# A change to a kernel

A Trainium2 kernel in raw Bass. Each change is traced through the code before it is run; then its result is given, and at the end why.

## The inputs

The reference program's inputs, by name, type and shape:

~~~text
x: float32 [3125, 128]
src: int32 [50000]
dst: int32 [50000]
edge_attr_32: float32 [50000, 32]
L0_gnn_W1: float32 [512, 128]
L0_gnn_b1: float32 [512]
L0_gnn_W2: float32 [128, 512]
L0_gnn_b2: float32 [128]
L1_gnn_epsilon: float32 [1]
L1_gnn_We: float32 [32, 128]
L1_gnn_be: float32 [128]
L1_gnn_W1: float32 [128, 128]
L1_gnn_b1: float32 [128]
L1_gnn_g1: float32 [128]
L1_gnn_beta1: float32 [128]
L1_gnn_W2: float32 [128, 128]
L1_gnn_b2: float32 [128]
L1_gnn_g2: float32 [128]
L1_gnn_beta2: float32 [128]
L2_gnn_W1: float32 [128, 128]
L2_gnn_b1: float32 [128]
L2_gnn_W2: float32 [128, 128]
L2_gnn_b2: float32 [128]
L3_gnn_Mw: float32 [3, 128, 256]
L3_gnn_Mb: float32 [3, 128]
L3_gnn_Uw: float32 [3, 128, 1664]
L3_gnn_Ub: float32 [3, 128]
L3_gnn_bn_g: float32 [3, 128]
L3_gnn_bn_b: float32 [3, 128]
L3_gnn_mix_w: float32 [3, 128, 128]
L3_gnn_mix_b: float32 [3, 128]
L3_gnn_ln_g: float32 [3, 128]
L3_gnn_ln_b: float32 [3, 128]
~~~

## The kernel

This version passes the check below. Parts that the changes do not touch are left out, as marked.

~~~python
from contextlib import ExitStack
import numpy as np
import concourse.bass as bass
from concourse import mybir
F32 = mybir.dt.float32
BF16 = mybir.dt.bfloat16
F16 = mybir.dt.float16
I32 = mybir.dt.int32
ALU = mybir.AluOpType
ACT = mybir.ActivationFunctionType
AX = mybir.AxisListType
RMAX = bass.bass_isa.ReduceOp.max
ds = bass.ds
P = 128
N = 3125
E = 50000
D = 128
NB = -(-N // P)
NP = NB * P
# ... lines 20 to 23 left out
NW = NP // WD
KEYS = NB * WD
LAYERS = 3
GB = 5
NG = NB // GB
# ... lines 29 to 32 left out
CB = 512
NCB = -(-NP // CB)
# ... lines 35 to 37 left out
TC = 4
EC = 9
ET = 3
EG = -(-(-(-E // P)) // EC)
NT = -(-(-(-E // P)) // ET)
EL = -(-E // P) - EC * (EG - 1)
ETURNS = [NB // 3, (EG - 2 - 3 * (NB // 3)) // 3]
assert EG - 2 == 3 * sum(ETURNS) and -(-E // P) <= TC * P
# ... lines 46 to 52 stand in the diff
Q = 4
GT = -(-T // Q)
RING = 4
PAIRS = -(-NB // 2)
FINISHED = {2: 7 * NB, 3: 9 * NB, 4: 11 * NB}
def cols_of(g):
    return range(Q * g, min(T, Q * g + Q))
def loads_before(layer, slot):
# ... lines 61 to 70 left out
WEIGHTS = {
    "L0_W1T": [P, HID], "L0_b1": [P, HC], "L0_W2T": [P, HC, D],
    "L1_W1": [P, D], "L1_W2": [P, D], "L1_cols": [P, 7],
    "L2_W1": [P, D], "L2_W2": [P, D],
# ... lines 75 to 81 left out
def gnn_kernel(nc, ins, out):
    at_part = [nc.dram_tensor(f"at_part{i}", [NB, P, NB * P], BF16, kind="Internal").ap() for i in range(2)]
    a_dram = nc.dram_tensor("a_dram", [NP, D], F32, kind="Internal").ap()
    x3_dram = nc.dram_tensor("x3_dram", [P, NB, D], F32, kind="Internal").ap()
    scan_dram = nc.dram_tensor("scan_dram", [EP + 1, 2 * D], F32, kind="Internal").ap()
    sel_dram = nc.dram_tensor("sel_dram", [P, NP], F32, kind="Internal").ap()
    sums_dram = nc.dram_tensor("sums_dram", [EP + 1, D], F32, kind="Internal").ap()
    with ExitStack() as ctx:
        def sb(name, shape, dt):
            return ctx.enter_context(nc.sbuf_tensor(name, shape, dt))
        def sem(name):
            return ctx.enter_context(nc.semaphore(name))
        psum = ctx.enter_context(nc.psum_tensor("psum", [P, 8 * 512], F32))
        identity = sb("identity", [P, P], F32)
# ... lines 96 to 107 left out
        weights = {name: sb("w_" + name, shape, F32) for name, shape in WEIGHTS.items()}
# ... lines 109 to 119 left out
        stats = sb("stats", [P, NB, 6], F32)
        mv = sb("mv", [P, NB, 2], F32)
        rstd = sb("rstd", [P, NB], F32)
        std = sb("std", [P, NB], F32)
        cstats = sb("cstats", [P, 7, 6], F32)
        cmv = sb("cmv", [P, 2], F32)
        cstd = sb("cstd", [P, 1], F32)
        cscale = sb("cscale", [P, 1], F32)
# ... lines 128 to 133 stand in the diff
        def sbb(name, shape, dt):
            return bctx.enter_context(nc.sbuf_tensor(name, shape, dt))
        line_ones = sbb("line_ones", [P, LT], F32)
        places = sbb("places", [P, LT], F32)
        turn_of = sbb("turn_of", [P, LT], F32)
        upto = sbb("upto", [P, P], F32)
        window_ends = sbb("window_ends", [P, 2], F32)
        lane = sbb("lane", [P, 1], F32)
# ... lines 142 to 176 left out
        sums = sbb("sums", [P, NW], F32)
# ... lines 178 to 184 left out
        row_below = sbb("row_below", [P, NP], F16)
# ... lines 186 to 194 left out
        hs = sb("hs", [P, NB, 6, D], BF16)
        slab = [sb(f"slab{i}", [P, NB * P], BF16) for i in range(3)]
        slab_rest = sb("slab_rest", [P, NB * P], BF16)
        agg = sb("agg", [P, NB, D], F32)
        g = sb("g", [P, NB, D], F32)
        ft = sb("ft", [P, NP], F32)
        ft2 = sb("ft2", [P, NP], F32)
        turned = sb("turned", [P, 2, 4 * D], F32)
# ... lines 203 to 234 left out
        s_dve = sem("s_dve")
# ... lines 236 to 288 left out
        s_hi = sem("s_hi")
        s_r1 = sem("s_r1")
        s_mid = sem("s_mid")
# ... lines 292 to 298 left out
        s_trc = sem("s_trc")
        s_mm = sem("s_mm")
        s_res = sem("s_res")
# ... lines 302 to 309 left out
        s_mixed = sem("s_mixed")
        s_leak = sem("s_leak")
        s_rstd = sem("s_rstd")
        s_leaked = sem("s_leaked")
        s_added = sem("s_added")
        s_norm = sem("s_norm")
        s_hid = sem("s_hid")
        s_hidr = sem("s_hidr")
# ... lines 318 to 323 stand in the diff
        s_merged = sem("s_merged")
        s_y = sem("s_y")
        s_e = sem("s_e")
        s_grp = sem("s_grp")
        s_bu = sem("s_bu")
        s_ab = sem("s_ab")
        s_a_out = sem("s_a_out")
        s_gat = [sem(f"s_gat{i}") for i in range(RING)]
# ... lines 332 to 365 left out
        def bank(i):
            return psum[:, i * 512:(i + 1) * 512]
# ... lines 368 to 377 left out
        def turned_at(b):
            return turned[:, b % 3 // 2, b % 3 % 2 * P:b % 3 % 2 * P + P]
        def beside_edges(eng, c, body, group, normal=None, unroll=False, opening=None):
# ... lines 381 to 416 left out
        def _(sp):
# ... lines 418 to 422 left out
            for name in ONCE:
                sp.dma_start(weights[name][:], ins["in_" + name]).then_inc(s_w, 16)
# ... lines 425 to 613 left out
        def _(dve):
            made = [0]
            def step(ins_):
                made[0] += 1
                ins_.then_inc(s_dve, 1)
                dve.wait_ge(s_dve, made[0])
# ... lines 620 to 666 left out
            for c in range(TC):
                last = V.tensor_scalar(pick[:, c, :], tile_at[:], lane[:, 0:1], float(c * P), ALU.subtract,
# ... lines 669 to 716 left out
            groups_done = [0]
            def by_groups(op):
                for b in range(NB):
                    ins_ = op(b)
                    if b % GB == GB - 1:
                        ins_.then_inc(s_group, 1)
                groups_done[0] += NG
                dve.wait_ge(s_group, groups_done[0])
                dve.sem_inc(s_rows, 1)
            def split(n, source, at):
                for i in range(NG):
                    group = slice(GB * i, GB * i + GB)
                    dve.wait_ge(s_hi, NG * n + (i + 1))
                    V.tensor_tensor(agg[:, group, :], source[:, group, :], hs[:, group, at, :],
                                    ALU.subtract).then_inc(s_r1, 1)
                for i in range(NG):
                    group = slice(GB * i, GB * i + GB)
                    dve.wait_ge(s_mid, NG * n + (i + 1))
                    V.tensor_tensor(hs[:, group, at + 2, :], agg[:, group, :], hs[:, group, at + 1, :],
                                    ALU.subtract).then_inc(s_hs, 1)
                dve.wait_ge(s_hs, NG * n + NG)
# ... lines 738 to 750 left out
            def normal_rows(i, part, n=3):
                now = slice(3 * i, 3 * i + n)
                if part == 3:
                    dve.wait_ge(s_fin, 4 * (3 * i + n) + finished[0])
                    for k in range(n):
                        last = V.bn_aggr(row(mv, 3 * i + k), row(stats, 3 * i + k))
                    last.then_inc(s_ln_stats, 1)
                elif part == 0:
                    dve.wait_ge(s_ln_std, i + 1)
                    V.reciprocal(rstd[:, now], std[:, now]).then_inc(s_ln_rstd, 1)
                    dve.wait_ge(s_ln_rstd, i + 1)
                    for k in range(n):
                        last = V.tensor_scalar(row(x, 3 * i + k), row(agg, 3 * i + k), row(mv, 3 * i + k)[:, 0:1],
                                               rstd[:, ds(3 * i + k, 1)], ALU.subtract, ALU.mult)
                    last.then_inc(s_ln_x, 1)
                elif part == 1:
                    dve.wait_ge(s_ln_hi, i + 1)
                    V.tensor_tensor(agg[:, now, :], x[:, now, :], hs[:, now, 3, :], ALU.subtract).then_inc(s_ln_rest, 1)
                else:
                    dve.wait_ge(s_ln_mid, i + 1)
                    V.tensor_tensor(hs[:, now, 5, :], agg[:, now, :], hs[:, now, 4, :], ALU.subtract).then_inc(s_ln_lo, 1)
# ... lines 772 to 775 left out
            def gather_sums(c, *finish, behind=None, late=0):
                def take(b, slot, turn):
                    dve.wait_ge(s_spmm, NB * c + b + 4)
                    V.tensor_reduce(row(agg, b), bank(slot)[:, 0:3 * D].rearrange("p (s f) -> p f s", s=3),
                                    AX.X, ALU.add).then_inc(s_agg, 1)
                    dve.wait_ge(s_agg, NB * c + b + 4)
                    for j, next_step in enumerate(finish):
                        if j:
                            dve.wait_ge(s_fin, len(finish) * b + (finished[0] + j))
                        next_step(b, row(agg, b)).then_inc(s_fin, 1)
                if c == 0:
                    beside_edges(dve, c, take, edge_chain)
                elif c == 1:
# ... lines 789 to 805 left out
            def layer_norm(source, stds):
                if source is not None:
                    for b in range(NB):
                        last = V.bn_stats(stats[:, b, :], source[:, b, :])
                    step(last)
                for b in range(NB):
                    last = V.bn_aggr(mv[:, b, :], stats[:, b, :])
                last.then_inc(s_rows, 1)
                dve.wait_ge(s_std, stds)
                step(V.reciprocal(rstd[:], std[:]))
            def normalized(target, source):
                return lambda b: V.tensor_scalar(target[:, b, :], source[:, b, :], mv[:, b, 0:1], rstd[:, b:b + 1],
# ... lines 818 to 829 stand in the diff
                    dve.wait_ge(s_mm, base + (b + 1))
                    take(b, bank(4 + b % 2)).then_inc(s_res, 1)
            step(V.tensor_scalar(d_self[:], deg[:], 1.0, None, ALU.add))
            V.tensor_scalar(some[:], deg[:], 0.5, None, ALU.is_ge).then_inc(s_rows, 1)
            cols, rows3 = weights["L1_cols"], weights["rows"]
            dve.wait_ge(s_w, 16 * (1 + len(ONCE)))
            V.tensor_scalar(one_eps[:], cols[:, 6:7], 1.0, None, ALU.add)
            V.tensor_tensor(std[:], end_f[:], deg[:], ALU.subtract)
# ... lines 838 to 841 left out
            step(V.scalar_tensor_tensor(std[:], pk[:], float(T), std[:], ALU.mult, ALU.subtract))
            V.scalar_tensor_tensor(pk[:], std[:], 0.5, pk[:], ALU.is_ge, ALU.mult)
# ... lines 844 to 846 left out
            dve.wait_ge(s_std, 1)
            step(V.tensor_scalar(log4[:], log4[:], 0.25, None, ALU.mult))
            V.reciprocal(inv4[:], log4[:])
            V.reciprocal(rdeg[:], d_self[:])
            step(V.reciprocal(dinv[:], root[:]))
# ... lines 852 to 858 left out
            by_groups(lambda b: V.tensor_scalar(g[:, b, :], x[:, b, :], dinv[:, b:b + 1], None, ALU.mult))
            split(0, g, 0)
            gather_sums(0, plus(g), times(dinv),
                        lambda b, rows: V.tensor_scalar(ft2[:, ds(b * P, P)], iota_p[:], pk[:, ds(b, 1)], None,
                                                        ALU.is_equal))
            dve.sem_inc(s_sel, 1)
            dve.sem_inc(s_rows, 1)
            results(0, NB, lambda b, ps: V.tensor_scalar(g[:, b, :], ps[:, 0:D], dinv[:, b:b + 1], None, ALU.mult))
            dve.wait_ge(s_res, NB)
            dve.sem_inc(s_rows, 1)
            split(1, g, 0)
            gather_sums(1, plus(g),
                        lambda b, rows: V.scalar_tensor_tensor(rows, rows, dinv[:, ds(b, 1)], rows3[:, 0, :],
                                                               ALU.mult, ALU.add),
                        lambda b, rows: V.scalar_tensor_tensor(rows, rows, 0.0, row(x, b), ALU.max, ALU.add),
                        lambda b, rows: V.bn_stats(row(stats, b), rows))
            dve.sem_inc(s_rows, 2)
            dve.wait_ge(s_eends, 16 * NB)
            def result_of(base, r, take):
                dve.wait_ge(s_mm, base + (r + 1))
                take(r, bank(3 + r % 3)[:, P:2 * P]).then_inc(s_res, 1)
                dve.wait_ge(s_res, base + (r + 1))
            def first_hidden(b):
                r = b - 3
                if r >= 0:
                    result_of(NB, r, lambda r, ps: V.tensor_scalar(blk(ft, r), ps, cols[:, 0:1], None, ALU.add))
                    if r % (CB // P) == CB // P - 1 or r == NB - 1:
                        ins_ = chunk_stats(ft, r // (CB // P))
                        if r == NB - 1:
                            step(ins_)
            gather_sums(2, plus(edge_sum),
                        lambda b, rows: V.scalar_tensor_tensor(rows, row(x, b), one_eps[:, 0:1], rows,
                                                               ALU.mult, ALU.add),
                        behind=first_hidden, late=3)
# ... lines 893 to 920 stand in the diff
                if 0 <= r < NB:
                    dve.wait_ge(s_ln_hi, ahead + r + 1)
                    V.tensor_tensor(agg[:, r, :], g[:, r, :], hs[:, r, 3, :], ALU.subtract).then_inc(s_ln_rest, 1)
                r = b - 5
                if 0 <= r < NB:
                    dve.wait_ge(s_ln_mid, ahead + r + 1)
                    V.tensor_tensor(hs[:, r, 5, :], agg[:, r, :], hs[:, r, 4, :], ALU.subtract).then_inc(s_ln_lo, 1)
            gather_sums(3, plus(x), times(rdeg), behind=leaky_and_split, late=5)
            dve.wait_ge(s_ln_lo, ahead + NB)
            dve.sem_inc(s_r1, NG)
            dve.sem_inc(s_hs, NG)
            dve.sem_inc(s_rows, 2)
# ... lines 933 to 939 stand in the diff
                r = b - 4
                if 0 <= r < NB:
                    dve.wait_ge(s_ln_std, ahead + r + 1)
                    step(V.reciprocal(rstd[:, r:r + 1], std[:, r:r + 1]))
                    V.tensor_scalar(x[:, r, :], agg[:, r, :], mv[:, r, 0:1], rstd[:, r:r + 1], ALU.subtract,
                                    ALU.mult).then_inc(s_ln_x, 1)
            gather_sums(4, plus(g), times(rdeg), behind=layer_out, late=4)
            dve.wait_ge(s_ln_x, ahead + 2 * NB)
            dve.sem_inc(s_rows, 3)
            lrows, lcols = weights["L3_rows"], weights["L3_cols"]
            def take_g(l, i):
                dve.wait_ge(s_gm, NG * l + i + 1)
                at = 2048 + 1024 * (i % 2)
                V.tensor_copy(flat(g)[:, GB * D * i:GB * D * (i + 1)], psum[:, at:at + GB * D]).then_inc(s_g, 1)
# ... lines 954 to 965 left out
            for l in range(LAYERS):
# ... lines 967 to 972 left out
                V.tensor_copy(cstats[:, 0, 0:1], dinv[:, 0:1]).then_inc(s_rows, 1)
                V.tensor_tensor(ft[:], flat(g), flat(g), ALU.mult).then_inc(s_rows, 1)
                dve.wait_ge(s_rows, told(2))
                split(2 * l + 4, g, 0)
                split(2 * l + 5, ft[:].rearrange("p (b f) -> p b f", b=NB), 3)
                dve.wait_ge(s_lw, 16 * len(LATER) * l + 16 * len(LATER))
                dve.wait_ge(s_ab, NB * l + NB)
                def both_sums(b, odd):
                    n = NB * l + b
                    dve.wait_ge(s_spmm, n + (NB * 5 + 4))
                    for k in range(2):
                        last = V.tensor_reduce(var_tmp[:, k, :], bank(2 + 2 * odd + k)[:, 0:3 * D].rearrange(
                            "p (s f) -> p f s", s=3), AX.X, ALU.add)
                    last.then_inc(s_agg, 1)
                def variances(b):
# ... lines 988 to 990 left out
                    V.tensor_tensor(var_tmp[:, 1, :], var_tmp[:, 1, :], ft[:, ds(b * D, D)], ALU.add).then_inc(s_var, 1)
# ... lines 992 to 997 left out
                    V.tensor_tensor(var_tmp[:, 3, :], var_tmp[:, 1, :], var_tmp[:, 2, :], ALU.subtract).then_inc(
# ... lines 999 to 1002 left out
                def take_part(b):
                    n = NB * l + b
                    u0 = ft2[:, ds(b * D, D)]
                    ps = bank(7)
                    dve.wait_ge(s_vmm, n + 2)
                    V.tensor_tensor(row(edge_sum, b), row(edge_sum, b), lrows[:, 0, :], ALU.add)
                    V.scalar_tensor_tensor(u0, ps[:, D:2 * D], log4[:, ds(b, 1)], u0, ALU.mult, ALU.add).then_inc(
# ... lines 1010 to 1014 left out
                    V.tensor_tensor(u0, ps[:, 0:D], u0, ALU.add).then_inc(s_take, 1)
                    dve.wait_ge(s_take, 3 * n + 6)
                    V.tensor_tensor(u0, u0, lrows[:, 1, :], ALU.add).then_inc(s_vu, 1)
                def columns(turn, k):
# ... lines 1019 to 1026 left out
                    for j in range(n):
# ... lines 1028 to 1039 left out
                        V.scalar_tensor_tensor(at[:, D:2 * D], before[:, D:2 * D], mark, rows,
                                               ALU.subtract, ALU.min).then_inc(s_run, 1)
# ... lines 1042 to 1066 left out
                for e, (first_op, then_op) in enumerate(((ALU.add, ALU.max), (ALU.add, ALU.min))):
                    last = V.tensor_tensor_scan(carry_t[:, e, 1:P + 1], mask_turn[:, e, :], bank(0)[:, e * P:(e + 1) * P],
# ... lines 1069 to 1086 left out
                for i in range(PAIRS):
                    at = slice(2 * i, min(NB, 2 * i + 2))
                    ps = bank(2 + i % 4).rearrange("p (b s f) -> p b s f", b=2, s=2)[:, 0:at.stop - at.start]
# ... lines 1090 to 1095 left out
                for b in range(NB):
# ... lines 1097 to 1101 left out
                    ps = bank(2 + b % 2)
# ... lines 1103 to 1108 left out
                    if b >= 3 and (b - 3) % (CB // P) == CB // P - 1:
                        dve.wait_ge(s_act, NB * l + (b - 2))
                        last = chunk_stats(flat(edge_sum), (b - 3) // (CB // P))
                dve.wait_ge(s_act, NB * l + NB)
                for i in range((NB - 3) // (CB // P), NCB):
                    last = chunk_stats(flat(edge_sum), i)
# ... lines 1115 to 1133 left out
                for j in range(NCB):
                    at = slice(4 * j, min(NB, 4 * j + 4))
                    rows, ps = agg[:, at, :], bank(j)[:, 0:(at.stop - at.start) * D].rearrange("p (b f) -> p b f", f=D)
# ... lines 1137 to 1141 left out
                for b in range(NB):
                    last = V.bn_aggr(mv[:, b, :], stats[:, b, :])
# ... lines 1144 to 1174 left out
        def _(act):
            A = nc.scalar
# ... lines 1177 to 1189 left out
            with act.Fori(0, NB) as b:
                for h in range(2):
# ... lines 1192 to 1204 left out
                    if h == 0:
# ... lines 1206 to 1208 left out
                        for k in range(2):
                            last = A.activation(below[:, k, :], rows, ACT.Relu, bias=node[:, k, ds(b, 1)], scale=-1.0,
# ... lines 1211 to 1216 left out
            def split(n, source, at, groups=None, between=None):
                for i in range(NG):
                    group = slice(GB * i, GB * i + GB)
                    if groups is not None:
                        act.wait_ge(s_group, groups + (i + 1))
                    A.copy(hs[:, group, at, :], source[:, group, :]).then_inc(s_hi, 1)
                    if between:
                        between()
                for i in range(NG):
                    group = slice(GB * i, GB * i + GB)
                    act.wait_ge(s_r1, NG * n + (i + 1))
                    A.copy(hs[:, group, at + 1, :], agg[:, group, :]).then_inc(s_mid, 1)
                    if between:
                        between()
            def turned_blocks(trs, trcs, mms, width):
                for b in range(NB):
                    act.wait_ge(s_tr, trs + (b + 1))
                    if b >= 2:
                        act.wait_ge(s_mm, mms + (b - 1))
                    A.copy(turned[:, b % 2, 0:width], bank(b % 2)[:, 0:width]).then_inc(s_trc, 1)
            def edge_features(e, slot, use, n):
# ... lines 1238 to 1241 left out
                for q in range(-(-n // ET)):
# ... lines 1243 to 1245 left out
                    A.activation(esum[:, slot, ET * q:ET * q + m, :].rearrange("p j f -> p (j f)"),
                                 bank(5 + q)[:, 0:m * D], ACT.Relu).then_inc(s_ef, 1)
# ... lines 1248 to 1251 left out
            def root_of(rows, target, source, e):
                act.wait_ge(s_rows, rows)
                A.activation(target, source, ACT.Sqrt, bias=eps[:, e:e + 1]).then_inc(s_std, 1)
            act.wait_ge(s_flag, 2)
            act.dma_start(scan_dram[EP:EP + 1, :], far_row[:]).then_inc(s_far, 16)
            act.wait_ge(s_rows, 1)
            A.activation(log4[:], d_self[:], ACT.Ln, bias=ones[:, 0:1])
            A.activation(root[:], d_self[:], ACT.Sqrt).then_inc(s_std, 1)
            split(0, g, 0, groups=0)
            beside_edges(act, 0, None, edge_features)
            cols = weights["L1_cols"]
            for i in range(NB + 1):
                if i < NB:
# ... lines 1265 to 1267 left out
                    A.copy(turned[:, i % 2, 0:D], bank(i % 2)[:, 0:D]).then_inc(s_trc, 1)
                if i >= 1:
                    b = i - 1
                    act.wait_ge(s_hid, b + 1)
                    if b >= 2:
                        act.wait_ge(s_mm, b - 1)
                    for k in range(HC):
                        last = A.activation(hidden[:, b % 2, k, :], bank(2 + b % 2)[:, k * P:(k + 1) * P], ACT.Relu,
                                            bias=weights["L0_b1"][:, k:k + 1])
                    last.then_inc(s_hidr, 1)
            act.wait_ge(s_rows, 4)
            sel_groups = [0]
            def copy_sel():
                i = sel_groups[0]
                if i < NG:
                    act.wait_ge(s_sel_turned, i + 1)
                    at = 1024 * (i % 2)
                    A.copy(ft[:, GB * P * i:GB * P * (i + 1)], psum[:, at:at + GB * P]).then_inc(s_sel_copy, 1)
                sel_groups[0] += 1
            def normal_rows(i, part, n=3):
                now = ds(3 * i, n)
                if part == 0:
                    act.wait_ge(s_ln_stats, i + 1)
                    A.activation(std[:, now], mv[:, now, 1:2].rearrange("p b s -> p (b s)"), ACT.Sqrt,
                                 bias=eps[:, 0:1]).then_inc(s_ln_std, 1)
                    act.wait_ge(s_ln_x, i + 1)
                    A.copy(hs[:, now, 3, :], x[:, now, :]).then_inc(s_ln_hi, 1)
                elif part == 1:
                    act.wait_ge(s_ln_rest, i + 1)
                    A.copy(hs[:, now, 4, :], agg[:, now, :]).then_inc(s_ln_mid, 1)
            split(1, g, 0, between=copy_sel)
            beside_edges(act, 1, None, edge_features, normal_rows)
            act.wait_ge(s_eback, 1)
            A.copy(ecarry[:], bank(7)[:, 0:P]).then_inc(s_ecarry, 1)
            for part in range(2):
                normal_rows(NB // 3, part, 1)
            act.sem_inc(s_std, 1)
            def sel_block(b, slot, turn):
                act.wait_ge(s_prime, 1)
                act.wait_ge(s_spmm, NB * 2 + b + 1)
                A.copy(hidden[:, 0, slot, :], ft[:, ds(b * P, P)]).then_inc(s_sel_now, 1)
            def copy_turned(b, trs, mms):
                act.wait_ge(s_tr, trs + (b + 1))
                if b >= 3:
                    act.wait_ge(s_mm, mms + (b - 2))
                A.copy(turned_at(b), bank(3 + b % 3)[:, 0:P]).then_inc(s_trc, 1)
            act.wait_ge(s_sel_copy, NG)
            for i in range(NB + 2):
                if i < NB:
                    sel_block(i, i % 3, i // 3)
                if i >= 2:
                    copy_turned(i - 2, NB, NB)
            root_of(8, cstd[:], cmv[:, 1:2], 0)
            act.wait_ge(s_rows, 9)
            for i in range(7):
                c = slice(i * 512, min(NP, (i + 1) * 512))
# ... lines 1324 to 1340 stand in the diff
                    A.copy(hs[:, r, 3, :], g[:, r, :]).then_inc(s_ln_hi, 1)
                r = i - 3
                if r >= 0:
                    act.wait_ge(s_ln_rest, ahead + r + 1)
                    A.copy(hs[:, r, 4, :], agg[:, r, :]).then_inc(s_ln_mid, 1)
            act.sem_inc(s_hi, NG)
# ... lines 1347 to 1353 stand in the diff
                    A.activation(std[:, r:r + 1], mv[:, r, 1:2], ACT.Sqrt, bias=eps[:, 0:1]).then_inc(s_ln_std, 1)
            act.sem_inc(s_std, 1)
            def copy_xt(l, i):
                act.wait_ge(s_xt, NG * l + i + 1)
                at = 1024 * (i % 2)
                A.copy(ft2[:, GB * P * i:GB * P * (i + 1)], psum[:, at:at + GB * P]).then_inc(s_xc, 1)
            for i in range(NG):
                copy_xt(0, i)
            for l in range(LAYERS):
                def told(k):
                    return V_LAYER * l + V_X3 + k
                mms = NB * l + MM3
                taken, turns = [0], [0]
                def take_bu():
                    turns[0] += 1
                    while taken[0] < NB and taken[0] * 4 * NG < turns[0] * NB:
                        b = taken[0]
                        act.wait_ge(s_bu, NB * l + (b + 1))
                        A.copy(edge_sum[:, b, :], bank(6 + b % 2)[:, 0:D])
                        A.copy(ft2[:, b * P:(b + 1) * P], bank(6 + b % 2)[:, D:2 * D]).then_inc(s_ab, 1)
                        taken[0] += 1
                act.wait_ge(s_rows, told(1))
                split(2 * l + 4, g, 0, between=take_bu)
                act.wait_ge(s_rows, told(2))
                split(2 * l + 5, ft[:].rearrange("p (b f) -> p b f", b=NB), 3, between=take_bu)
                assert taken[0] == NB
                def deviations(b):
# ... lines 1381 to 1383 left out
                    A.activation(std_now[:], var_now[:], ACT.Sqrt, bias=eps[:, 1:2]).then_inc(s_std_now, 1)
                def var_turned(b):
# ... lines 1386 to 1390 left out
                    A.copy(vturned[:], bank(6)[:, 0:2 * D]).then_inc(s_vturned, 1)
# ... lines 1392 to 1395 left out
                A.copy(carry[:], bank(1)[:, 0:2 * D]).then_inc(s_carry, 1)
                deviations(NB - 1)
                var_turned(NB - 1)
                for i in range(NB + 2):
                    if i < NB:
                        act.wait_ge(s_tr, NB * l + (4 * NB + i + 1))
                        if i >= 2:
                            act.wait_ge(s_mm, mms + (i - 1))
                        A.copy(turned[:, i % 2, 0:2 * D], bank(i % 2)[:, 0:2 * D]).then_inc(s_trc, 1)
                    if i >= 2:
                        b = i - 2
                        act.wait_ge(s_ut, NB * l + (b + 3))
                        A.mul(edge_sum[:, b, :], bank(4 + b % 2)[:, 0:D], float(np.sqrt(np.float32(1.0 / N)))).then_inc(
                            s_act, 1)
                root_of(told(3), cstd[:], cmv[:, 1:2], 0)
                for j in range(NCB):
                    at = slice(4 * j, min(NB, 4 * j + 4))
                    act.wait_ge(s_mixed, NCB * l + j + 1)
                    A.mul(agg[:, at, :], bank(j)[:, 0:(at.stop - at.start) * D].rearrange("p (b f) -> p b f", f=D),
# ... lines 1415 to 1418 left out
                def normalize(i):
                    for b in range(GB * i, GB * i + GB):
                        last = A.activation(agg[:, b, :], agg[:, b, :], ACT.Identity, bias=minus_mean[:, b:b + 1],
                                            scale=rstd[:, b:b + 1])
                    last.then_inc(s_norm, 1)
# ... lines 1424 to 1437 left out
        def _(pe):
            T_ = nc.tensor
# ... lines 1440 to 1448 left out
            def tables(k, lo, hi):
                pe.wait_ge(s_picks, 1)
                for c in range(TC):
                    mm = T_.matmul(bank(4 + k)[:, 0:hi - lo], keys[:, c, :], pick[:, c, lo:hi], start=(c == 0),
                                   stop=(c == TC - 1))
                mm.then_inc(s_keys, 1)
# ... lines 1455 to 1462 left out
            for b in range(NB):
                mm = T_.matmul(bank(0)[:, b:b + 1], row_below[:, b * P:(b + 1) * P], one16[:], start=True, stop=True)
# ... lines 1465 to 1474 left out
            def tiles(m, h, start):
                for j in range(TW):
                    pe.wait_ge(s_prime, 1)
                    pe.wait_ge(s_oh, TW * m + (j + 1))
                    for lo, hi in chunks:
                        mm = T_.matmul(psum[:, 2048 * h + lo:2048 * h + hi], onehot_lane[:, j, :], onehot_key[:, j, lo:hi],
                                       start=(start and j == 0), stop=False, skip_group_check=True)
                    mm.then_inc(s_tile, 1)
            def without_first_part(b, h):
# ... lines 1484 to 1486 left out
                for lo, hi in chunks:
                    mm = T_.matmul(psum[:, 2048 * (1 - h) + lo:2048 * (1 - h) + hi], minus_one[:],
# ... lines 1489 to 1513 left out
            def sums(c, n):
                flag = pe.value_load(overflow[0:1, 0:1], min_val=0, max_val=1)
                def one(b, slot, turn, halves=None):
                    pe.wait_ge(s_slab[slot], 16 * (SLABS[slot] * c + turn) + 16)
                    pe.wait_ge(s_agg, NB * c + b + 1)
                    count_products(pe, [bank(slot)], [3 if c in (2, 4) else 0], slab[slot], range(NB - 1), flag, c, b,
                                   slot, halves)
                def first():
                    one(0, 0, 0, n)
                return one, first
            def count_products(pe, banks, ats, counts, ks, flag, c, b, slot=0, halves=None):
# ... lines 1525 to 1534 left out
                with pe.If(flag > 0):
                    pe.wait_ge(s_prime, 1)
                    pe.wait_ge(s_slab_rest, 16 * (NB * c + b) + 16)
                    for k in range(NB):
                        for ps, at in zip(banks, ats):
                            mm = T_.matmul(ps[:, 0:3 * D], slab_rest[:, k * P:(k + 1) * P],
# ... lines 1541 to 1549 left out
                for ps, at in zip(banks, ats):
                    mm = T_.matmul(ps[:, 0:3 * D], counts[:, k * P:(k + 1) * P],
                                  hs[:, k, at:at + 3, :].rearrange("p s f -> p (s f)"), start=False, stop=True,
                                  skip_group_check=True)
                mm.then_inc(s_spmm, 1)
# ... lines 1555 to 1562 left out
            def turn(b, source, trcs):
                if b >= 2:
                    pe.wait_ge(s_trc, trcs + (b - 1))
                T_.transpose(bank(b % 2)[:, 0:P], source[:, b, :], identity[:]).then_inc(s_tr, 1)
            def turned_products(source, trcs, ress, product):
                for i in range(NB + 1):
                    if i < NB and source is not None:
                        turn(i, source, trcs)
                    if i >= 1:
                        b = i - 1
                        pe.wait_ge(s_trc, trcs + (b + 1))
                        if b >= 2:
                            pe.wait_ge(s_res, ress + (b - 1))
                        product(bank(4 + b % 2), turned[:, b % 2, 0:P]).then_inc(s_mm, 1)
            def with_products(c, one, first, trcs, ress, product):
                for b in range(NB + 2):
                    if b == 0 and first:
                        first()
                    elif b < NB:
                        one(b, b % 3, b // 3)
                    if 1 <= b <= NB:
                        r = b - 1
                        pe.wait_ge(s_fin, FINISHED[c] + 2 * r + 2)
                        if r >= 3:
                            pe.wait_ge(s_res, ress + (r - 2))
                        T_.transpose(bank(3 + r % 3)[:, 0:P], agg[:, r, :], identity[:]).then_inc(s_tr, 1)
                    if b >= 2:
                        r = b - 2
                        pe.wait_ge(s_trc, trcs + (r + 1))
                        product(bank(3 + r % 3)[:, P:2 * P], turned_at(r)).then_inc(s_mm, 1)
            def from_rows(w, width):
                return lambda ps, t: T_.matmul(ps[:, 0:width], t, w, start=True, stop=True, skip_group_check=True)
            pe.wait_ge(s_rows, 1)
            pe.wait_ge(s_w, 16 * (1 + len(ONCE)))
            pe.wait_ge(s_rows, 2)
            pe.wait_ge(s_we3, 16)
            one, first = sums(0, 0)
            beside_edges(pe, 0, one, edge_products, opening=first)
            pe.wait_ge(s_rows, 3)
            for i in range(NB + 2):
                if i < NB:
                    turn(i, agg, 0)
                if 1 <= i <= NB:
                    b = i - 1
                    pe.wait_ge(s_trc, b + 1)
                    if b >= 2:
                        pe.wait_ge(s_hidr, b - 1)
                    for k in range(HC):
                        mm = T_.matmul(bank(2 + b % 2)[:, k * P:(k + 1) * P], weights["L0_W1T"][:, k * P:(k + 1) * P],
                                      turned[:, b % 2, 0:P], start=True, stop=True, skip_group_check=True)
                    mm.then_inc(s_hid, 1)
                if i >= 2:
                    b = i - 2
                    pe.wait_ge(s_hidr, b + 1)
                    if b >= 2:
                        pe.wait_ge(s_res, b - 1)
                    for k in range(HC):
                        mm = T_.matmul(bank(4 + b % 2)[:, 0:D], hidden[:, b % 2, k, :], weights["L0_W2T"][:, k, :],
                                      start=(k == 0), stop=(k == HC - 1))
                    mm.then_inc(s_mm, 1)
            pe.wait_ge(s_sel, 1)
            for i in range(NG):
                if i >= 2:
                    pe.wait_ge(s_sel_copy, i - 1)
                for j in range(GB):
                    at, b = 1024 * (i % 2) + j * P, GB * i + j
                    mm = T_.transpose(psum[:, at:at + P], ft2[:, b * P:(b + 1) * P], identity[:])
                mm.then_inc(s_sel_turned, 1)
            pe.wait_ge(s_sel_copy, NG)
            one, first = sums(1, 1)
# ... lines 1633 to 1635 left out
            T_.transpose(bank(6)[:, 0:P], esum[:, (EG - 1) % 3, EL - 1, :], identity[:]).then_inc(s_etr, 1)
            pe.wait_ge(s_ecarry_t, 1)
            T_.transpose(bank(7)[:, 0:P], ecarry_t[:, 0:P], identity[:]).then_inc(s_eback, 1)
            pe.wait_ge(s_ecarry, 1)
            pe.wait_ge(s_sel_copy, NG)
            pe.wait_ge(s_ln_lo, NB // 3 + 1)
            with_products(2, sums(2, 0)[0], None, NB, NB,
                          lambda ps, t: T_.matmul(ps, weights["L1_W1"][:], t, start=True, stop=True,
                                                  skip_group_check=True))
# ... lines 1645 to 1670 stand in the diff
                        at = 1024 * (i % 2) + j * P
                        mm = T_.transpose(psum[:, at:at + P], x[:, GB * i + j, :], identity[:])
                    mm.then_inc(s_xt, 1)
                def source_part(k):
                    pe.wait_ge(s_xc, NG * l + (k + 1))
                    if k >= 2:
                        pe.wait_ge(s_g, NG * l + (k - 1))
                    for j in range(GB):
                        at, b = 2048 + 1024 * (k % 2) + j * D, GB * k + j
                        mm = T_.matmul(psum[:, at:at + D], ft2[:, b * P:(b + 1) * P], weights["M"][:, 0:D],
                                      start=True, stop=True, skip_group_check=True)
                    mm.then_inc(s_gm, 1)
# ... lines 1683 to 1688 left out
                for b in range(NB):
                    if b >= 2:
                        pe.wait_ge(s_ab, NB * l + (b - 1))
                    T_.matmul(bank(6 + b % 2)[:, 0:2 * D], ft2[:, b * P:(b + 1) * P], weights["M"][:, D:3 * D],
# ... lines 1693 to 1697 left out
                def turn_var(b):
# ... lines 1699 to 1701 left out
                    T_.transpose(bank(6)[:, 0:P], std_now[:], identity[:])
                    T_.transpose(bank(6)[:, P:2 * P], var_now[:], identity[:]).then_inc(s_vtr, 1)
                def var_products(b):
# ... lines 1705 to 1707 left out
                    T_.matmul(bank(7)[:, 0:3 * D], vturned[:, 0:P], weights["U"][:, 2, :], start=True, stop=False)
                    T_.matmul(bank(7)[:, 0:3 * D], vturned[:, P:2 * P], weights["U"][:, 3, :], start=False,
# ... lines 1710 to 1723 left out
                for e in range(2):
                    mm = T_.transpose(bank(0)[:, e * P:(e + 1) * P], final[:, e * D:(e + 1) * D], identity[:])
                mm.then_inc(s_last_turned, 1)
                pe.wait_ge(s_carry_t, l + 1)
                for e in range(2):
                    mm = T_.transpose(bank(1)[:, e * P:(e + 1) * P], carry_t[:, e, 0:P], identity[:])
                mm.then_inc(s_carry_back, 1)
# ... lines 1731 to 1733 left out
                for i in range(PAIRS):
                    if i >= 4:
                        pe.wait_ge(s_own, PAIRS * l + i - 3)
                    for j in range(min(2, NB - 2 * i)):
                        mm = T_.matmul(bank(2 + i % 4)[:, j * 2 * D:(j + 1) * 2 * D], agg[:, 2 * i + j, :], carry[:],
                                       start=True, stop=True, skip_group_check=True)
                    mm.then_inc(s_carry_mm, 1)
# ... lines 1741 to 1744 left out
                for i in range(NB + 2):
                    if i < NB:
                        if i % GB == 0:
                            pe.wait_ge(s_merged, NG * l + (i // GB + 1))
                        if i >= 2:
                            pe.wait_ge(s_trc, trcs + (i - 1))
                        for j in range(2):
                            mm = T_.transpose(bank(i % 2)[:, j * P:(j + 1) * P], ends[:, i, j, :], identity[:])
                        mm.then_inc(s_tr, 1)
                    if 1 <= i <= NB:
                        b = i - 1
                        pe.wait_ge(s_trc, trcs + (b + 1))
                        if b >= 2:
                            pe.wait_ge(s_u, NB * l + (b - 1))
                        for j in range(2):
                            mm = T_.matmul(bank(2 + b % 2)[:, 0:3 * D], turned[:, b % 2, j * P:(j + 1) * P],
                                          weights["U"][:, j, :], start=(j == 0), stop=(j == 1))
                        mm.then_inc(s_mm, 1)
                    if i >= 2:
# ... lines 1764 to 1767 left out
                        T_.transpose(bank(4 + b % 2)[:, 0:P], u_row[:, b % 2, :], identity[:]).then_inc(s_ut, 1)
                pe.wait_ge(s_rows, told(4))
# ... lines 1770 to 1802 left out
        at = attr.reshape(AE, P, T)[:, :, j::ET].transpose(0, 2, 1)
# ... lines 1804 to 1855 left out
~~~

## The check

Each version is built for the chip and then run in the instruction-level simulator with its race detector on. The run must end, and the outputs must be finite and agree with the reference within bounds. A version can fail by a data race, a semaphore race, a deadlock, NaN or inf, wrong values, a read of memory that it has not written, or a refusal by the build. The simulator fills memory that was never written with NaN and refuses most reads of bytes that still belong to an earlier tile.

## Change 1, to the kernel above

~~~diff
--- before.py
+++ after.py
@@ -46,7 +46,8 @@
 EP0 = 3 * EC
 V_X3, V_LAYER = 18, 5
 S_X3, S_LAYER = 6, 2
-MM3 = 5 * NB + 7
+MM3 = 4 * NB + 2 * NCB
+EARLY = 2 * GB
 CALLS = 5
 T = -(-E // P)
 EP = P * T
@@ -128,6 +129,7 @@
         cshift = sb("cshift", [P, 1], F32)
         mix_now = sb("mix_now", [P, D], F32)
         minus_mean = sb("minus_mean", [P, NB], F32)
+        centre = sb("centre", [P, 1], F32)
         eps = sb("eps", [P, 2], F32)
         one_eps = sb("one_eps", [P, 1], F32)
         bctx = ExitStack()
@@ -318,6 +320,11 @@
         s_rows = sem("s_rows")
         s_group = sem("s_group")
         s_std = sem("s_std")
+        s_second = sem("s_second")
+        s_early_mv = sem("s_early_mv")
+        s_early_std = sem("s_early_std")
+        s_early_rstd = sem("s_early_rstd")
+        s_early_x = sem("s_early_x")
         s_x3 = sem("s_x3")
         s_lm = sem("s_lm")
         s_lw = sem("s_lw")
@@ -818,12 +825,18 @@
                                                  ALU.subtract, ALU.mult)
             def chunk_stats(source, i):
                 return V.bn_stats(cstats[:, i, :], source[:, i * CB:min(N, (i + 1) * CB)])
-            def batch_norm(gamma, beta, stds):
+            def batch_norm(gamma, beta, stds, bias=None):
                 V.bn_aggr(cmv[:], cstats[:].rearrange("p a b -> p (a b)")).then_inc(s_rows, 1)
+                mean = cmv[:, 0:1]
+                if bias is not None:
+                    dve.wait_ge(s_rows, 10)
+                    step(V.tensor_tensor(centre[:], mean, bias, ALU.add))
+                    step(V.tensor_tensor(centre[:], centre[:], bias, ALU.subtract))
+                    mean = centre[:]
                 dve.wait_ge(s_std, stds)
                 step(V.reciprocal(cscale[:], cstd[:]))
                 step(V.tensor_tensor(cscale[:], cscale[:], gamma, ALU.mult))
-                step(V.tensor_tensor(cshift[:], cmv[:, 0:1], cscale[:], ALU.mult))
+                step(V.tensor_tensor(cshift[:], mean, cscale[:], ALU.mult))
                 V.tensor_tensor(cshift[:], beta, cshift[:], ALU.subtract).then_inc(s_rows, 1)
             def results(base, n, take):
                 for b in range(n):
@@ -893,28 +906,48 @@
             dve.sem_inc(s_rows, 1)
             batch_norm(cols[:, 1:2], cols[:, 2:3], 3)
             for i in range(NCB):
-                c = slice(i * CB, min(NP, (i + 1) * CB))
                 dve.wait_ge(s_mm, 2 * NB + i + 1)
-                V.tensor_scalar(ft2[:, c], bank(4 + i % 2)[:, 0:c.stop - c.start], cols[:, 3:4], None,
-                                ALU.add).then_inc(s_res, 1)
-                dve.wait_ge(s_res, 2 * NB + i + 1)
-                last = chunk_stats(ft2, i)
+                V.bn_stats(cstats[:, i, :], bank(i)[:, 0:min(N, (i + 1) * CB) - i * CB]).then_inc(s_res, 1)
+            dve.wait_ge(s_res, 2 * NB + NCB)
+            batch_norm(cols[:, 4:5], cols[:, 5:6], 4, bias=cols[:, 3:4])
+            for i in range(NCB):
+                at = slice(4 * i, min(NB, 4 * i + 4))
+                ps = bank((i + 7) % 8)[:, 0:(at.stop - at.start) * D].rearrange("p (b f) -> p b f", f=D)
+                dve.wait_ge(s_mm, 2 * NB + NCB + i + 1)
+                V.tensor_tensor(agg[:, at, :], ps, x[:, at, :], ALU.add).then_inc(s_res, 1)
+                dve.wait_ge(s_res, 2 * NB + NCB + i + 1)
+                for b in range(at.start, at.stop):
+                    last = V.bn_stats(stats[:, b, :], agg[:, b, :])
+                if i == 2:
+                    step(last)
+                    for b in range(EARLY):
+                        last = V.bn_aggr(mv[:, b, :], stats[:, b, :])
+                    last.then_inc(s_early_mv, 1)
+                elif i == 3:
+                    dve.wait_ge(s_early_std, 1)
+                    step(V.reciprocal(rstd[:, 0:EARLY], std[:, 0:EARLY]))
+                    V.scalar_tensor_tensor(minus_mean[:, 0:EARLY], mv[:, 0:EARLY, 0], -1.0, rstd[:, 0:EARLY],
+                                           ALU.mult, ALU.mult).then_inc(s_early_rstd, 1)
             step(last)
-            batch_norm(cols[:, 4:5], cols[:, 5:6], 4)
-            for b in range(NB):
-                dve.wait_ge(s_mm, 2 * NB + NCB + b + 1)
-                V.tensor_tensor(agg[:, b, :], bank(4 + b % 2)[:, 0:D], x[:, b, :], ALU.add).then_inc(s_res, 1)
-                dve.wait_ge(s_res, 2 * NB + NCB + b + 1)
-                last = V.bn_stats(stats[:, b, :], agg[:, b, :])
-            step(last)
-            layer_norm(None, 5)
-            by_groups(normalized(x, agg))
+            for b in range(EARLY, NB):
+                last = V.bn_aggr(mv[:, b, :], stats[:, b, :])
+            last.then_inc(s_rows, 1)
+            dve.wait_ge(s_std, 5)
+            step(V.reciprocal(rstd[:, EARLY:NB], std[:, EARLY:NB]))
+            for b in range(EARLY, NB):
+                last = normalized(x, agg)(b)
+                if b % GB == GB - 1:
+                    last.then_inc(s_group, 1)
+            groups_done[0] += NG - EARLY // GB
+            dve.wait_ge(s_group, groups_done[0])
+            dve.wait_ge(s_early_x, EARLY // GB)
+            dve.sem_inc(s_rows, 1)
             split(2, x, 0)
             ahead = NB // 3 + 1
             def leaky_and_split(b):
                 r = b - 3
                 if 0 <= r < NB:
-                    result_of(3 * NB + NCB, r, lambda r, ps: V.tensor_tensor(g[:, r, :], ps, rows3[:, 1, :], ALU.add))
+                    result_of(2 * NB + 2 * NCB, r, lambda r, ps: V.tensor_tensor(g[:, r, :], ps, rows3[:, 1, :], ALU.add))
                     V.scalar_tensor_tensor(g[:, r, :], g[:, r, :], 0.01, g[:, r, :], ALU.mult, ALU.max).then_inc(
                         s_ln_x, 1)
                 r = b - 4
@@ -933,7 +966,7 @@
             def layer_out(b):
                 r = b - 3
                 if 0 <= r < NB:
-                    result_of(4 * NB + NCB, r, lambda r, ps: V.tensor_tensor(agg[:, r, :], ps, rows3[:, 2, :], ALU.add))
+                    result_of(3 * NB + 2 * NCB, r, lambda r, ps: V.tensor_tensor(agg[:, r, :], ps, rows3[:, 2, :], ALU.add))
                     step(V.tensor_tensor(agg[:, r, :], agg[:, r, :], x[:, r, :], ALU.add))
                     step(V.bn_stats(stats[:, r, :], agg[:, r, :]))
                     V.bn_aggr(mv[:, r, :], stats[:, r, :]).then_inc(s_ln_stats, 1)
@@ -1324,17 +1357,34 @@
                 A.activation(ft[:, c], ft[:, c], ACT.Relu, bias=cshift[:, 0:1], scale=cscale[:, 0:1]).then_inc(s_z, 1)
             root_of(10, cstd[:], cmv[:, 1:2], 0)
             act.wait_ge(s_rows, 11)
-            for b in range(NB):
-                if b >= 2:
-                    act.wait_ge(s_mm, 2 * NB + 7 + b - 1)
-                A.activation(turned[:, b % 2, 0:D], ft2[:, b * P:(b + 1) * P], ACT.Relu, bias=cshift[:, 0:1],
-                             scale=cscale[:, 0:1]).then_inc(s_trc, 1)
-            root_of(12, std[:], mv[:, :, 1], 0)
-            split(2, x, 0, groups=NG)
+            for i in range(NCB):
+                c = slice(i * CB, min(NP, (i + 1) * CB))
+                A.activation(ft2[:, c], bank(i)[:, 0:c.stop - c.start], ACT.Relu, bias=cshift[:, 0:1],
+                             scale=cscale[:, 0:1]).then_inc(s_second, 1)
+            act.wait_ge(s_early_mv, 1)
+            A.activation(std[:, 0:EARLY], mv[:, 0:EARLY, 1], ACT.Sqrt, bias=eps[:, 0:1]).then_inc(s_early_std, 1)
+            act.wait_ge(s_early_rstd, 1)
+            for b in range(EARLY):
+                last = A.activation(x[:, b, :], agg[:, b, :], ACT.Identity, bias=minus_mean[:, b:b + 1],
+                                    scale=rstd[:, b:b + 1])
+                if b % GB == GB - 1:
+                    last.then_inc(s_early_x, 1)
+            root_of(12, std[:, EARLY:NB], mv[:, EARLY:NB, 1], 0)
+            for i in range(NG):
+                group = slice(GB * i, GB * i + GB)
+                if GB * i < EARLY:
+                    act.wait_ge(s_early_x, i + 1)
+                else:
+                    act.wait_ge(s_group, NG + i - EARLY // GB + 1)
+                A.copy(hs[:, group, 0, :], x[:, group, :]).then_inc(s_hi, 1)
+            for i in range(NG):
+                group = slice(GB * i, GB * i + GB)
+                act.wait_ge(s_r1, 2 * NG + i + 1)
+                A.copy(hs[:, group, 1, :], agg[:, group, :]).then_inc(s_mid, 1)
             ahead = NB // 3 + 1
             for i in range(NB + 3):
                 if i < NB:
-                    copy_turned(i, 2 * NB, 3 * NB + NCB)
+                    copy_turned(i, 2 * NB, 2 * NB + 2 * NCB)
                 r = i - 2
                 if 0 <= r < NB:
                     act.wait_ge(s_ln_x, ahead + r + 1)
@@ -1347,7 +1397,7 @@
             act.sem_inc(s_mid, NG)
             for i in range(NB + 2):
                 if i < NB:
-                    copy_turned(i, 3 * NB, 4 * NB + NCB)
+                    copy_turned(i, 3 * NB, 3 * NB + 2 * NCB)
                 r = i - 2
                 if r >= 0:
                     act.wait_ge(s_ln_stats, ahead + r + 1)
@@ -1645,26 +1695,28 @@
             for i in range(7):
                 c = slice(i * 512, min(NP, (i + 1) * 512))
                 pe.wait_ge(s_z, i + 1)
-                if i >= 2:
-                    pe.wait_ge(s_res, 2 * NB + i - 1)
-                T_.matmul(bank(4 + i % 2)[:, 0:c.stop - c.start], weights["L1_W2"][:], ft[:, c], start=True,
+                T_.matmul(bank(i)[:, 0:c.stop - c.start], weights["L1_W2"][:], ft[:, c], start=True,
                          stop=True).then_inc(s_mm, 1)
-            pe.wait_ge(s_rows, 11)
-            turned_products(None, 2 * NB, 2 * NB + 7, lambda ps, t: T_.transpose(ps[:, 0:P], t, identity[:]))
-            with_products(3, *sums(3, 2), 3 * NB, 3 * NB + NCB, from_rows(weights["L2_W1"][:], D))
-            with_products(4, *sums(4, 3), 4 * NB, 4 * NB + NCB, from_rows(weights["L2_W2"][:], D))
+            for i in range(NCB):
+                pe.wait_ge(s_second, i + 1)
+                for b in range(4 * i, min(NB, 4 * i + 4)):
+                    mm = T_.transpose(bank((i + 7) % 8)[:, (b - 4 * i) * P:(b - 4 * i + 1) * P], ft2[:, b * P:(b + 1) * P],
+                                      identity[:])
+                mm.then_inc(s_mm, 1)
+            with_products(3, *sums(3, 2), 2 * NB, 2 * NB + 2 * NCB, from_rows(weights["L2_W1"][:], D))
+            with_products(4, *sums(4, 3), 3 * NB, 3 * NB + 2 * NCB, from_rows(weights["L2_W2"][:], D))
             for l in range(LAYERS):
                 def told(k):
                     return V_LAYER * l + V_X3 + k
                 pe.wait_ge(s_lm, 16 * l + 16)
-                trcs = NB * l + 5 * NB
+                trcs = NB * l + 4 * NB
                 def turn_x(i):
                     if l:
                         pe.wait_ge(s_grp, NG * l + (i + 1))
                     else:
                         pe.wait_ge(s_ln_x, NB // 3 + 1 + NB + GB * (i + 1))
                     if l == 0 and i == 1:
-                        pe.wait_ge(s_res, 5 * NB + NCB)
+                        pe.wait_ge(s_res, 4 * NB + 2 * NCB)
                     if i >= 2:
                         pe.wait_ge(s_xc, NG * l + (i - 1))
                     for j in range(GB):
~~~

### Trace

1. Hunks in order.
   - `MM3` becomes `4*NB + 2*NCB`; `EARLY = 2*GB` is 10.
   - New buffer `centre` [P,1]; five new semaphores.
   - DVE: `batch_norm` gains `bias`. Statistics are read from PSUM banks 0..6, residual adds go by chunk from bank `(i+7)%8`, and the layer norm splits into rows 0..9 and 10..24.
   - Bases in `leaky_and_split` and `layer_out` change.
   - ACT: Relu goes bank i to `ft2` (`s_second`), then early std, early `x`, and an inlined split.
   - PE: seven matmuls go to banks 0..6, seven chunks of transposes to banks 7,0..5. The bases, `trcs` and the `turn_x` wait change.

2. Constants: NB=25, NCB=7, NG=5. `s_mm`: layer 0 gives 25, `with_products(2)` 25, matmuls 7, transpose chunks 7, `with_products(3)` and `(4)` 25 each: 114 = `4*25+14`. `s_res` has the same make-up: 25+25+7+7+25+25 = 114, as `turn_x` now waits. `s_trc` loses the 25 copies of the removed ACT loop, so the bases become 50 and 75, then 100 for the layers. `s_tr` never counted the removed loop, because `turned_products(None, ...)` skipped `turn`; `copy_turned(i, 2 * NB, ...)` and `4 * NB + i + 1` stay right. All visible users agree.

3. `s_rows`: `root_of(8`, then 9, bracket the first norm; the second gives 10 (`bn_aggr`) and 11 (`cshift`). `dve.wait_ge(s_rows, 10)` therefore waits for its own `bn_aggr`, and `mean` is landed before `centre` reads it. Row statistics give 12, the `sem_inc` 13, then +2 and +3 make 18 = `V_X3`. `s_std`: 1, `sem_inc` 2, then 3, 4, 5 and the later `sem_inc` 6 = `S_X3`. Early std uses its own semaphore.

4. First PE loop. Does `T_.matmul(bank(i)...)`, without the removed `s_res` wait, overwrite a bank in use? Trip 0 writes bank 0, trip 3 bank 3, trip 6 bank 6 (128 columns), each once. Earlier readers of banks 0..2 are DVE reductions and of 3..5 DVE `result_of` and ACT `copy_turned`. `s_z` follows `s_rows` 9, which follows those DVE waits, and ACT's copies precede `s_z` in its FIFO. Bank 6 last held the edge transpose, and PE had waited on `s_ecarry_t`, after it; the reader itself is in left-out lines. Bank 7 was read by ACT into `ecarry`, and `pe.wait_ge(s_ecarry, 1)` covers it.

5. DVE statistics. Trip 0 waits `s_mm` 51 and reads bank 0; trip 6 waits 57 and reads 3125-3072 = 53 columns of bank 6. PE meanwhile writes other banks. The Trainium skill's PSUM page lets VectorE read PSUM at element alignment, and one PSUM input is used. `dve.wait_ge(s_res, 2 * NB + NCB)` = 57 precedes `bn_aggr`.

6. Algebra: formerly z+b was normalised with mean m+b. Now z is scaled with `beta - centre*scale`, where centre = (m+b)-b, nearly m; the variance is shift-invariant. Each `centre` instruction is a `step`, so the same-engine read-after-write is fenced. Is `cscale` overwritten while ACT still uses it for `ft`? DVE reaches there after `s_mm` 57, hence after `s_z` 7. That closes it.

7. Three engines in the second half. ACT waits `s_rows` 11, after all DVE statistics, and reads bank i. PE chunk 0 waits `s_second` 1 and writes bank 7. Chunk 1 waits 2 and writes bank 0, read at ACT trip 0. Chunk 3 waits 4 and writes bank 2. Chunk 6 waits 7 and writes bank 5, read at trip 5. While PE writes bank i-1, ACT may read only banks above i. DVE reads bank `(i+7)%8` after `s_mm` 57+i+1, when PE has moved to the next bank. No two engines share a bank; the PSUM page's collision rule is kept.

8. Shapes: chunk 6 holds block 24, so one transpose, 128 columns; full chunks hold 4*128 = 512, one bank. Reader and writer formulas match. `ft2` columns 0..3199 are all written by ACT before PE reads them; earlier PE readers of `ft2` finished before `s_sel_turned`, which ACT awaited.

9. Early rows. After i=2, blocks 0..11 have statistics; `step(last)` fences them, `bn_aggr` fills `mv` 0..9, and the last increments `s_early_mv`. ACT, after its seven Relus, writes `std` 0..9. DVE at i=3 waits `s_early_std`, steps the reciprocal, and writes `minus_mean` with `s_early_rstd`. Can these waits form a cycle? ACT's Relus need only `s_rows` 11, PE needs `s_second`, and DVE i=2 needs PE. ACT then awaits DVE i=3, which needs only what ACT already issued. It ends.

10. ACT writes `x` rows 0..9. DVE read those rows at chunks 0..2, each followed by an `s_res` wait, before `s_early_rstd`. `x = agg*rstd - mean*rstd` is the same normalisation. ACT operands are [P,1] scale and bias with SBUF rows, legal for ACTIVATE. DVE does not write `agg` rows 0..9 meanwhile: chunk 2 is past, and later chunks begin at block 12.

11. Late rows: `root_of(12, std[:, EARLY:NB], ...)` covers 10..24 and DVE waits `s_std` 5. `s_group` rises at b=14, 19, 24 to 6, 7, 8; ACT waits `NG + i - 2 + 1` = 6, 7, 8 for i=2, 3, 4, and `s_early_x` 1, 2 for i=0, 1. DVE waits `s_group` 5+3 = 8 and `s_early_x` 2 before `sem_inc`.

12. Split 2: DVE waits `s_hi` 11.. before writing `agg`. ACT's early reads of `agg` precede those increments in its FIFO. The second loop waits `s_r1` 10+i+1, equal to the old `NG * n + (i + 1)`. No count is changed.

13. Could the first product of call 3 write bank 0 while DVE still reads it, now that early `x` exists? The `s_hi` copies come after `root_of(12`, so after `s_rows` 12 and every residual read. The exact `halves` waits are in left-out lines, though a product cannot be formed without the new `hs`. Transposes into banks 3..5 also wait on `s_fin` of call 3.

14. The removed `pe.wait_ge(s_rows, 11)` guarded reads of `turned` and banks 4 and 5; `s_second` now implies it. `turned_at(0..2)` is rewritten only after `s_tr` 51, issued by PE after the previous products, which complete in order. `rstd`, `std` and `minus_mean` are next rewritten after these readers.

15. Space: four bytes per partition, and five semaphores; the totals are in left-out lines. Left-out users of `s_res`, `s_trc` or `s_group` remain a small doubt.

16. The forecast is a pass. The riskiest new access is PE's transposes into banks just read by ACT, closed by `pe.wait_ge(s_second, i + 1)` with the rotation `(i + 7) % 8`. No fault appeared on the visible lines.

Verdict before the run: it passes the check (chance of passing: 88 in 100).

### Result

The version passed the check. It also gave the right result on a Trainium2 chip.

## Why change 1 passed

A near version failed with a data race:

~~~text
RaceCondition: Single-core race (core 0)
READ(cmv) without proper synchronization with prior op WRITE(cmv) which is DVE instruction #1952, but this READ is only synchronized with DVE instructions through #1951.
Prior Instruction I-4831 : DVE BNStatsAggregate wait:S[s_res]>=57 out=[dt.float32@cmv_set:[[2, 128], [1, 2]]] in=[dt.float32@cstats_set:[[42, 128], [1, 42]]]  update:S[s_rows]++1
Current Instruction I-4832 : DVE TensorTensor out=[dt.float32@centre_set:[[1, 128], [1, 1]]] in=[dt.float32@cmv_set:[[2, 128], [1, 1]], dt.float32@w_L1_cols_set+3:[[7, 128], [1, 1]]] op=AluOpType.add  update:S[s_dve]++1
~~~

From that version to this one:

~~~diff
--- before.py
+++ after.py
@@ -830,4 +830,5 @@
                 mean = cmv[:, 0:1]
                 if bias is not None:
+                    dve.wait_ge(s_rows, 10)
                     step(V.tensor_tensor(centre[:], mean, bias, ALU.add))
                     step(V.tensor_tensor(centre[:], centre[:], bias, ALU.subtract))
~~~

The place where it could most easily have broken is inside the new `batch_norm` branch. `V.bn_aggr(cmv[:], ...)` writes `cmv`, and the next DVE instruction, `V.tensor_tensor(centre[:], mean, bias, ALU.add)`, reads `cmv[:, 0:1]`. The line between them is `dve.wait_ge(s_rows, 10)`. `s_rows` stands at 9 after the first norm, so this `bn_aggr` makes it 10 and the wait holds the read until the mean has landed.

The near version lacks only that line. Its message names the pair: I-4831, the `BNStatsAggregate` with `S[s_rows]++1`, and I-4832, the `TensorTensor` into `centre`, synchronized only through DVE #1951. Without `bias`, the first DVE reader of `cmv` is the `cshift` product, behind `dve.wait_ge(s_std, stds)`, and ACT's `root_of` raises `s_std` only after waiting on `s_rows`. The new read comes before that wait, so it needed its own.

The deciding rule is the Trainium skill's VectorE page: queue order and the DRAIN do not make a same-engine read-after-write safe; a semaphore does. The near version was not run on a chip as far as shown; that page measured stale reads for similar pairs.

The PSUM rotation is kept by `pe.wait_ge(s_second, i + 1)` with `bank((i + 7) % 8)`.

The trace in hindsight. The forecast was right. Step 3 decided it: it counted `s_rows` to 10 and closed the read of `cmv` by the new wait, the very line the near version lacks. Step 16 ranked the PSUM rotation as riskier; that is a ranking, and steps 7 and 8 close it soundly.

Step 14 is wrong in one clause, and its conclusion stands: the removed `pe.wait_ge(s_rows, 11)` covered banks 4 and 5, while reads of `turned` were held by `pe.wait_ge(s_trc, trcs + (b + 1))` in `turned_products`. Recounted: `s_mm` and `s_res` reach 25+25+7+7+25+25 = 114, `s_group` reaches 8, `s_rows` reaches 18.

Steps 4, 13 and 15 lean partly on left-out lines: the reader of bank 6, the `halves` waits, and other users of the counts. The pass settles these doubts for the simulator; the right result on the chip agrees.

To carry over. When a change makes a VectorE instruction read an earlier VectorE result sooner than before, check that a semaphore wait that covers that producer, or an explicit drain, stands before the new read, since the old reader may have been covered only by a later cross-engine wait.
